# Double-buffering the three-way bf16 split of the Q/K projections, with the second buffer set in the attention-output storage

A Trainium2 kernel in raw Bass, reviewed for correctness before it was run.

## The reference

~~~python
import numpy as np
import jax
import jax.numpy as jnp
def _softmax(x, axis=-1):
    return jax.nn.softmax(x, axis=axis)
def _gelu(x):
    return jax.nn.gelu(x, approximate=True)
def _silu(x):
    return jax.nn.silu(x)
def _sigmoid(x):
    return jax.nn.sigmoid(x)
def _layernorm(x, axis=-1, eps=1e-05):
    m = jnp.mean(x, axis=axis, keepdims=True)
    v = jnp.var(x, axis=axis, keepdims=True)
    return (x - m) / jnp.sqrt(v + eps)
def _scatter_add(tgt, idx, src, axis=0):
    return tgt.at[idx].add(src)
def _segment_sum(src, seg, n):
    return jax.ops.segment_sum(src, seg, n)
kernel_name = 'mk_seq_postln_d1_jaxref_r8_ae1b4d'
def setup_inputs(seed: int=0):
    np.random.seed(seed)
    _w = jnp.asarray
    def _L0_attn_setup():
        import jax, jax.numpy as jnp
        import numpy as np
        D_MODEL = 256
        H = 16
        D_K = D_MODEL // H
        key = jax.random.key(seed)
        ks = jax.random.split(key, 9)
        b, n, d = (2, 256, D_MODEL)
        s = 1.0 / np.sqrt(d)
        return {'x': jax.random.normal(ks[0], (b, n, d), jnp.float32), 'Wq': jax.random.normal(ks[1], (d, d), jnp.float32) * s, 'bq': jax.random.normal(ks[2], (d,), jnp.float32) * 0.01, 'Wk': jax.random.normal(ks[3], (d, d), jnp.float32) * s, 'bk': jax.random.normal(ks[4], (d,), jnp.float32) * 0.01, 'Wv': jax.random.normal(ks[5], (d, d), jnp.float32) * s, 'bv': jax.random.normal(ks[6], (d,), jnp.float32) * 0.01, 'Wo': jax.random.normal(ks[7], (d, d), jnp.float32) * s, 'bo': jax.random.normal(ks[8], (d,), jnp.float32) * 0.01}
    _L0_attn_in = _L0_attn_setup()
    def _L0_ffn_setup():
        import jax, jax.numpy as jnp
        import numpy as np
        B, S, H = (1, 128, 256)
        F = 128
        E = 16
        K = 2
        NS = 1
        ROUTE_SCALE = 1.0
        key = jax.random.key(seed)
        ks = jax.random.split(key, 8)
        def w(k, shape, fan_in):
            return jax.random.normal(k, shape, jnp.float32) * fan_in ** (-0.5)
        return {'hidden_states': jax.random.normal(ks[0], (B, S, H), jnp.float32), 'gate_w': w(ks[1], (H, E), H), 'expert_bias': jnp.zeros((E,), jnp.float32), 'shared_gate_w': w(ks[2], (H, F * NS), H), 'shared_up_w': w(ks[3], (H, F * NS), H), 'shared_down_w': w(ks[4], (F * NS, H), F * NS), 'experts_gate_up': w(ks[5], (E, H, 2 * F), H), 'experts_down': w(ks[6], (E, F, H), F)}
    _L0_ffn_in = _L0_ffn_setup()
    _d = {'L0_attn_x': _L0_attn_in['x'], 'L0_attn_Wq': _L0_attn_in['Wq'], 'L0_attn_bq': _L0_attn_in['bq'], 'L0_attn_Wk': _L0_attn_in['Wk'], 'L0_attn_bk': _L0_attn_in['bk'], 'L0_attn_Wv': _L0_attn_in['Wv'], 'L0_attn_bv': _L0_attn_in['bv'], 'L0_attn_Wo': _L0_attn_in['Wo'], 'L0_attn_bo': _L0_attn_in['bo'], 'L0_ffn_gate_w': _L0_ffn_in['gate_w'], 'L0_ffn_expert_bias': _L0_ffn_in['expert_bias'], 'L0_ffn_shared_gate_w': _L0_ffn_in['shared_gate_w'], 'L0_ffn_shared_up_w': _L0_ffn_in['shared_up_w'], 'L0_ffn_shared_down_w': _L0_ffn_in['shared_down_w'], 'L0_ffn_experts_gate_up': _L0_ffn_in['experts_gate_up'], 'L0_ffn_experts_down': _L0_ffn_in['experts_down']}
    _x0 = _d['L0_attn_x']
    _d['L0_attn_x'] = jax.random.normal(jax.random.fold_in(jax.random.key(seed), 1), (4, 1024, 256), dtype=_x0.dtype)
    del _x0
    return _d
def reference(L0_attn_x, L0_attn_Wq, L0_attn_bq, L0_attn_Wk, L0_attn_bk, L0_attn_Wv, L0_attn_bv, L0_attn_Wo, L0_attn_bo, L0_ffn_gate_w, L0_ffn_expert_bias, L0_ffn_shared_gate_w, L0_ffn_shared_up_w, L0_ffn_shared_down_w, L0_ffn_experts_gate_up, L0_ffn_experts_down):
    def _L0_attn_ref(x, Wq, bq, Wk, bk, Wv, bv, Wo, bo):
        import jax, jax.numpy as jnp
        import numpy as np
        D_MODEL = 256
        H = 16
        D_K = D_MODEL // H
        b, n, d = x.shape
        h, dk = (H, D_K)
        def split_heads(t):
            return t.reshape(b, n, h, dk).transpose(0, 2, 1, 3)
        q = split_heads(x @ Wq + bq)
        k = split_heads(x @ Wk + bk)
        v = split_heads(x @ Wv + bv)
        scores = jnp.einsum('bhqd,bhkd->bhqk', q, k) / jnp.sqrt(jnp.float32(dk))
        causal = jnp.tril(jnp.ones((n, n), dtype=bool))
        scores = jnp.where(causal[None, None], scores, -jnp.inf)
        attn = jax.nn.softmax(scores, axis=-1)
        out = jnp.einsum('bhqk,bhkd->bhqd', attn, v)
        out = out.transpose(0, 2, 1, 3).reshape(b, n, d)
        return out @ Wo + bo
    def _L0_ffn_ref(hidden_states, gate_w, expert_bias, shared_gate_w, shared_up_w, shared_down_w, experts_gate_up, experts_down):
        import jax, jax.numpy as jnp
        import numpy as np
        B, S, H = (1, 128, 256)
        F = 128
        E = 16
        K = 2
        NS = 1
        ROUTE_SCALE = 1.0
        b, s, h = hidden_states.shape
        x = hidden_states.reshape(-1, h)
        T = x.shape[0]
        router_logits = (x @ gate_w).astype(jnp.float32)
        scores = jax.nn.sigmoid(router_logits)
        _, selected = jax.lax.top_k(scores + expert_bias[None, :], K)
        top_scores = jnp.take_along_axis(scores, selected, axis=1)
        top_scores = top_scores / (top_scores.sum(-1, keepdims=True) + 1e-20)
        top_scores = top_scores * ROUTE_SCALE
        shared = jax.nn.silu(x @ shared_gate_w) * (x @ shared_up_w) @ shared_down_w
        comb = jnp.zeros((T, E), jnp.float32).at[jnp.arange(T)[:, None], selected].add(top_scores)
        routed = jnp.zeros_like(x)
        for e in range(E):
            gu = x @ experts_gate_up[e]
            g, u = jnp.split(gu, 2, axis=-1)
            routed = routed + comb[:, e:e + 1] * (jax.nn.silu(g) * u @ experts_down[e])
        return (shared + routed).reshape(b, s, h)
    x = L0_attn_x
    x = _layernorm(x + _L0_attn_ref(x, L0_attn_Wq, L0_attn_bq, L0_attn_Wk, L0_attn_bk, L0_attn_Wv, L0_attn_bv, L0_attn_Wo, L0_attn_bo), axis=-1)
    x = _layernorm(x + _L0_ffn_ref(x, L0_ffn_gate_w, L0_ffn_expert_bias, L0_ffn_shared_gate_w, L0_ffn_shared_up_w, L0_ffn_shared_down_w, L0_ffn_experts_gate_up, L0_ffn_experts_down), axis=-1)
    return x
_drawn_inputs = setup_inputs
def setup_inputs(seed=0):
    import zlib
    import numpy as np
    out = dict(_drawn_inputs(seed))
    spreads = {'L0_ffn_expert_bias': (0.0, 0.1)}
    factors = {'L0_attn_bq': 8.0, 'L0_attn_bk': 8.0}
    for name, (base, spread) in spreads.items():
        noise = np.random.default_rng([zlib.crc32(name.encode()), seed]).standard_normal(out[name].shape)
        drawn = base * np.exp(spread * noise) if base else spread * noise
        out[name] = jnp.asarray(drawn.astype(out[name].dtype))
    for name, factor in factors.items():
        out[name] = (out[name] * factor).astype(out[name].dtype)
    return out
~~~

## The kernel before

This version passed the check below.

Parts that the change does not touch are left out, as marked.

~~~python
from contextlib import ExitStack
import numpy as np
import concourse.bass as bass
from concourse import mybir
F32 = mybir.dt.float32
BF16 = mybir.dt.bfloat16
I32 = mybir.dt.int32
U32 = mybir.dt.uint32
ALU = mybir.AluOpType
ACT = mybir.ActivationFunctionType
AX = mybir.AxisListType
CONSTANTS = 7
P = 128
B, N, D = 4, 1024, 256
H, DK = 16, 16
DC = D // P
GH = 4
GROUPS = H // GH
GW = GH * DK
STEPS = B * GROUPS
CH = 512
HALVES = N // CH
CT = CH // P
NT = N // P
TILES = B * NT
E, F, TOPK = 16, 128, 2
EPS = 1e-5
NEG = -1e30
PRODUCTS = [(0, 0), (0, 1), (1, 0), (0, 2), (2, 0), (1, 1)]
KS = len(PRODUCTS) * DK
KM = KS + 3
UNITS = [(qc, kt) for qc in range(HALVES) for kt in range(CT * (qc + 1))]
NU = len(UNITS)
DIAG = [u for u, (qc, kt) in enumerate(UNITS) if kt >= CT * qc]
PSLOTS = 3
MAXES = []
for qt in range(NT):
    for half in range(qt // CT + 1):
        w = min(CH, (qt + 1) * P - half * CH)
        heads = 4 if w == P else 2 if w == 2 * P else 1
        MAXES += [(qt, h, heads, half, w) for h in range(0, GH, heads)]
NM = len(MAXES)
NM0 = sum(m[0] < CT for m in MAXES)
STACKS = 3
RING = [4, 5, 7]
# ... lines 46 to 48 left out
STEP = """
# ... lines 50 to 61 left out
TURN_AFTER = 3
ORDER = attention_order()
RING_USERS = [item for item in ORDER if item[0] in ("max", "turn_max", "turn_out")]
# ... lines 65 to 83 left out
EARLY = [("max", n) for n in range(NM)]
EARLY.insert(NM0 + TURN_AFTER, ("turn_max", 0))
EARLY_BANKS = [6, 7]
EARLY_CHUNKS = 3
# ... lines 88 to 93 left out
CHUNKS = B * HALVES
SPLIT = (5, 3)
SECTIONS = len(SPLIT)
SEC_TILES = [CT * c for c in SPLIT]
SEC_BLOCKS = [t * TOPK + E for t in SEC_TILES]
SEC_PAIRS = [n // 2 for n in SEC_BLOCKS]
CHUNK_AT, TILE_AT, BLOCK_AT, PAIR_AT = [[sum(of[:g]) for g in range(SECTIONS + 1)]
                                        for of in (SPLIT, SEC_TILES, SEC_BLOCKS, SEC_PAIRS)]
MOST_TILES, MOST_BLOCKS = max(SEC_TILES), max(SEC_BLOCKS)
PAIRS = PAIR_AT[SECTIONS]
ROW = D + 4
TRASH = TOPK * TILES * P
TRASHES = 12
ZSLOTS = 8
ZS = 6
def fills():
    parts = []
    for g in range(SECTIONS):
        n = 0
        while n < SEC_BLOCKS[g]:
            at = (BLOCK_AT[g] + n) % TRASHES
            size = min(TRASHES - at, SEC_BLOCKS[g] - n)
            parts.append((g, n, at, size))
            n += size
    return parts
FILLS = fills()
def wait_count(eng, sem, value):
# ... lines 121 to 126 left out
def staggered(eng, stages, count, base=0, turns=None, until=None, beside=None):
    lag = max(b for b, _ in stages)
    def turn(t, k2, r):
        for behind, stage in stages:
            if isinstance(t, int) and not base <= t - behind < base + count:
                continue
            stage(t - behind, k2 + (r - behind) // 2, (r - behind) % 2)
    low, high = turns or (base, base + count + lag)
    start = max(base + lag + 2, low)
    start += start % 2
    end = min(base + count, high, until or high) // 2 * 2
    if start >= end:
        start = end = high
    for t in range(low, start):
        turn(t, t // 2, t % 2)
    if start < end:
        with eng.Fori(start // 2, end // 2) as j:
            turn(2 * j, j, 0)
            turn(2 * j + 1, j, 1)
    for t in range(end, high):
        turn(t, t // 2, t % 2)
        if beside is not None:
            beside(t)
def build(nc, x, xT, Wq, bq, Wk, bk, Wv, bv, Wo, bo, gate_w, expert_bias, sg_w, su_w, sd_w, gu_w, down_w, out):
    with ExitStack() as ctx:
        def sb(name, shape, dt):
            return ctx.enter_context(nc.sbuf_tensor(name, shape, dt))
        def sem(name):
            return ctx.enter_context(nc.semaphore(name))
        def dram(name, shape, dt):
            return nc.dram_tensor(name, shape, dt, kind="Internal").ap()
# ... lines 158 to 160 left out
        ps = ctx.enter_context(nc.psum_tensor("ps", [P, 8, CH], F32))
# ... lines 162 to 186 left out
        y_ids = y_rows_all[:, :, D:ROW].bitcast(I32)
        a_all = sb("a_all", [P, NT, STEPS, GW], F32)
        sh_all = a_all[:, :, :, :].rearrange("p a b c -> p (a b c)").rearrange("p (t d) -> p t d", d=D)
        stacks = sb("stacks", [P, 2, 2, GH, N], BF16)
        yT_all = stacks[:, :, :, :, :].rearrange("p a b c d -> p (a b c d)").bitcast(F32) \
            .rearrange("p (c t) -> p c t", c=DC)
        work = sb("work", [P, 8208], F32)
        def piece(at, *dims):
            n = int(np.prod(dims))
            v = work[:, at:at + n]
# ... lines 197 to 215 left out
        MASK_AT = GH * N + TRASHES * ROW
        wide_mask = wgu[:, :, :, :].rearrange("p e c n -> p (e c n)")[:, MASK_AT:MASK_AT + CH]
        def masked_by_vector(n):
            qt, h0, heads, half, w = MAXES[n]
            return half == qt // CT and heads == 1
        stack_loaded = [sem(f"stack_loaded{r}") for r in range(STACKS)]
        def load_stacks(sp, i, r, low=0, high=len(PRODUCTS)):
            for n, (qp, kp) in list(enumerate(PRODUCTS))[low:high]:
                for s, (dst, part) in enumerate(((qs, qp), (ks, kp))):
                    sp.dma_start(dst[r][n * DK:(n + 1) * DK],
# ... lines 226 to 228 left out
        vg = [held.enter_context(nc.sbuf_tensor(f"vg{r}", [P, NT, GH, 32], F32)) for r in range(2)]
        vg.append(work[:, 6144:7168].rearrange("p (t h e) -> p t h e", t=NT, h=GH))
        oT = [held.enter_context(nc.sbuf_tensor(f"oT{r}", [P, CH], F32)) for r in range(2)]
        mT = [held.enter_context(nc.sbuf_tensor(f"mT{r}", [3 * GH, CH], BF16)) for r in range(2)]
        recip = held.enter_context(nc.sbuf_tensor("recip", [P, CT, GH], F32))
        m_neg = held.enter_context(nc.sbuf_tensor("m_neg", [P, NT, GH], F32))
        m_neg_late = held.enter_context(nc.sbuf_tensor("m_neg_late", [P, CT, GH], F32))
        m_rest = held.enter_context(nc.sbuf_tensor("m_rest", [P, NT, GH], F32))
        m_parts = held.enter_context(nc.sbuf_tensor("m_parts", [P, NT, 3, GH], BF16))
# ... lines 238 to 248 left out
        def piece_scores(pe, i, r, n, bank):
            qt, h0, heads, half, w = MAXES[n]
            for m in range(heads):
                dst = ps[:, bank, m * w:(m + 1) * w]
                diag = half == qt // CT and not masked_by_vector(n)
                mm = pe.matmul(dst, qs[r][0:KS, h0 + m, qt * P:(qt + 1) * P],
                               ks[r][0:KS, h0 + m, half * CH:half * CH + w], start=True, stop=not diag)
                if diag:
                    mm = pe.matmul(dst[:, w - P:w], ident_b[:, :], mask_b[:, :], start=False, stop=True)
# ... lines 258 to 265 left out
        def piece_maximum(dve, i, n, bank):
            qt, h, heads, half, w = MAXES[n]
            dst = m_neg[:, qt, h:h + heads] if half == 0 else m_neg_late[:, qt - CT, h:h + heads]
            if masked_by_vector(n):
                scores = ps[:, bank, 0:w]
                wait_apart(dve, score_max_ready, NM * i + n + 1, dve_waited)
                dve.tensor_tensor_reduce(out=scores, in0=scores, in1=wide_mask[:, CH - w:], scale=-1.0, scalar=-NEG,
                                         op0=ALU.add, op1=ALU.min, accum_out=dst).then_inc(reduced, 1)
                return
            dve.wait_ge(score_max_ready, NM * i + n + 1)
# ... lines 276 to 281 left out
        def max_parts(dve, i, qc):
# ... lines 283 to 293 left out
            dve.tensor_tensor(m_rest[:, tiles, :], m_neg[:, tiles, :], m_parts[:, tiles, 0, :],
                              ALU.subtract).then_inc(m_step, 1)
            dve.wait_ge(m_step, done + 2)
            dve.tensor_copy(m_parts[:, tiles, 1, :], m_rest[:, tiles, :]).then_inc(m_step, 1)
            dve.wait_ge(m_step, done + 3)
            dve.tensor_tensor(m_parts[:, tiles, 2, :], m_rest[:, tiles, :], m_parts[:, tiles, 1, :],
                              ALU.subtract).then_inc(m_ready[qc], 1)
        def load_max(sp, i, r, qc):
            sp.wait_ge(mT_copied[qc], i + 1)
            for part in range(3):
                sp.dma_start(qs[r][KS + part:KS + part + 1, :, qc * CH:(qc + 1) * CH],
                             mT[qc][part * GH:(part + 1) * GH, :]).then_inc(m_loaded[qc], 16)
        attnT = [piece(2048 + 1024 * r, DC, CH) for r in range(2)]
        xr = [piece(at, CT, D) for at in (7168, 1024, 4096, 0)]
        x_loaded = [sem(f"x_loaded{r}") for r in range(len(xr))]
        xb_ready = sem("xb_ready")
# ... lines 310 to 313 left out
        def add_bias(pool, c):
            r = c % len(xr)
            pool.wait_ge(x_loaded[r], 16 * (c // len(xr)) + 16)
            for t in range(CT):
                pool.tensor_tensor(xr[r][:, t, :], xr[r][:, t, :], bo_all[:, :], ALU.add).then_inc(xb_ready, 1)
        def copy_attn(act, c):
            act.wait_ge(aT_ready, c + 1)
            wait_count(act, wo_ready, 2 * c - 2)
            act.activation(attnT[c % 2], ps[:, 0:2, :], ACT.Copy).then_inc(aT_copied, 1)
        def turn_attn(pe, c):
            b, half = divmod(c, HALVES)
            wait_count(pe, aT_copied, c)
            for h in range(DC):
                groups = slice(b * GROUPS + h * GROUPS // DC, b * GROUPS + (h + 1) * GROUPS // DC)
                for t in range(CT):
                    mm = pe.transpose(ps[:, h, t * P:(t + 1) * P],
                                      a_all[:, half * CT + t, groups, :].rearrange("p g e -> p (g e)"),
                                      ident[:, :])
            mm.then_inc(aT_ready, 1)
        with ExitStack() as c1:
            xt = [piece(at, DC, CH) for at in (0, 1024, 7168)]
            rest = [piece(2048 + 512 * t, CH) for t in range(4)]
            parts = [piece(4096 + 768 * t, 768).bitcast(BF16).rearrange("p (r t) -> p r t", r=3) for t in range(4)]
            xt_loaded = [sem(f"xt_loaded{i}") for i in range(3)]
            proj_ready = [sem(f"proj_ready{t}") for t in range(4)]
            hi_ready = sem("hi_ready")
            rest_ready = [sem(f"rest_ready{t}") for t in range(4)]
            mid_ready = sem("mid_ready")
            lo_ready = sem("lo_ready")
            stored = [sem(f"stored{t}") for t in range(4)]
            v_ready = [sem(f"v_ready{i}") for i in range(2)]
            v_copied = [sem(f"v_copied{i}") for i in range(2)]
            big_loaded = sem("big_loaded")
            xT_v = xT.rearrange("(c p) t -> p c t", p=P)
            blank = wgu[:, :, :, :].rearrange("p e c n -> p (e c n)")[:, GH * N:GH * N + TRASHES * ROW] \
                .rearrange("p (b d) -> p b d", d=ROW)
            blank_ready = sem("blank_ready")
            def project_sync(sp):
                def load(c):
                    wait_count(sp, v_ready[1], c - 2)
                    sp.dma_start(xt[c % 3], xT_v[:, :, c * CH:(c + 1) * CH]).then_inc(xt_loaded[c % 3], 16)
                def store(c, stack):
                    b, half = divmod(c, HALVES)
                    if stack is not None:
                        for t in range(4):
                            sp.wait_ge(stored[t], 16 * HALVES)
                    for t in range(4):
                        sp.wait_ge(lo_ready, c * 4 + t + 1)
                        sp.dma_start(
                            qk_parts[t // 2, :, b * D + (t % 2) * P:b * D + (t % 2 + 1) * P, half * CH:(half + 1) * CH]
                            .rearrange("r p t -> p r t"), parts[t]).then_inc(stored[t], 16)
                        if stack is not None:
                            load_stacks(sp, stack, stack, t * len(PRODUCTS) // 4, (t + 1) * len(PRODUCTS) // 4)
                for c in range(3):
                    load(c)
                for c in range(CHUNKS):
                    if c == CHUNKS - 1:
                        load_max(sp, 0, 0, 0)
                    elif c + 3 < CHUNKS:
                        load(c + 3)
                    store(c, {2: 0, 4: 1}.get(c))
            def project_gpsimd(pool):
                pool.memset(ident[:, :], 0.0).then_inc(const_zeroed, 1)
                pool.memset(ident_b[:, :], 0.0).then_inc(const_zeroed, 1)
                pool.memset(mask_b[:, :], 0.0).then_inc(const_zeroed, 1)
                pool.memset(wide_mask, 0.0).then_inc(const_zeroed, 1)
                pool.memset(before_b[:, :], 0.0).then_inc(const_zeroed, 1)
                pool.memset(ones_b[:, :], 1.0).then_inc(const_zeroed, 1)
                pool.memset(minus_half[:, :], -0.5).then_inc(const_zeroed, 1)
                pool.wait_ge(const_zeroed, 7)
                pool.affine_select(out=ident[:, :], in_=ident[:, :], compare_op=ALU.not_equal, fill=1.0, base=0,
                                   pattern=[[-1, P]], channel_multiplier=1).then_inc(const_ready, 1)
                pool.affine_select(out=ident_b[:, :], in_=ident_b[:, :], compare_op=ALU.not_equal, fill=1.0, base=0,
# ... lines 387 to 394 left out
                pool.wait_ge(blank_ready, 1)
                pool.iota(blank[:, :, D:ROW].bitcast(I32), [[P, TRASHES], [0, ROW - D]], base=TRASH,
                          channel_multiplier=1).then_inc(blank_ready, 1)
                for r in range(2):
                    pool.memset(vg[r][:, :, :, DK:32], 1.0).then_inc(ones_ready, 1)
                pool.iota(iota_e[:, :], [[1, E]], base=0, channel_multiplier=0,
                          allow_small_or_imprecise_dtypes=True).then_inc(const_ready, 1)
                pool.iota(iota_blk[:, :], [[1, MOST_BLOCKS]], base=0, channel_multiplier=0,
                          allow_small_or_imprecise_dtypes=True).then_inc(const_ready, 1)
                def low(c, b, half):
                    for t in range(4):
                        pool.wait_ge(mid_ready, c * 4 + t + 1)
                        pool.tensor_tensor(parts[t][:, 2, :], rest[t], parts[t][:, 1, :],
                                           ALU.subtract).then_inc(lo_ready, 1)
                staggered(pool, [(0, low)], CHUNKS, turns=(0, 4))
                for i in range(2):
                    pool.wait_ge(v_copied[i], HALVES)
                values(pool, 0, 0)
                staggered(pool, [(0, low)], CHUNKS, turns=(4, CHUNKS))
            def project_scalar(act):
                for i, (w, bias) in enumerate(((Wq, bq), (Wk, bk))):
                    act.dma_start(wqk[:, i], w.rearrange("(c p) n -> p c n", p=P)).then_inc(wqk_loaded[i], 16)
                    act.dma_start(bqk[:, i], bias).then_inc(bqk_loaded, 16)
                act.dma_start(wv[:, :, :], Wv.rearrange("(c p) n -> p c n", p=P)).then_inc(wv_loaded, 16)
                act.dma_start(bv_all[:, :], bv.partition_broadcast(P)).then_inc(bv_loaded, 16)
                act.dma_start(bo_all[:, :], bo.partition_broadcast(P)).then_inc(big_loaded, 16)
                act.dma_start(ebias[:, :], expert_bias.partition_broadcast(P)).then_inc(big_loaded, 16)
                act.dma_start(wo[:, :, :], Wo.rearrange("(c p) n -> p c n", p=P)).then_inc(big_loaded, 16)
                act.dma_start(gate[:, :, :], gate_w.rearrange("(c p) n -> p c n", p=P)).then_inc(big_loaded, 16)
                act.dma_start(wsg[:, :, :], sg_w.rearrange("(c p) n -> p c n", p=P)).then_inc(big_loaded, 16)
                act.dma_start(wsu[:, :, :], su_w.rearrange("(c p) n -> p c n", p=P)).then_inc(big_loaded, 16)
                act.dma_start(wsd[:, :], sd_w).then_inc(big_loaded, 16)
                act.dma_start(wdn[:, :, :], down_w.rearrange("e p n -> p e n")).then_inc(big_loaded, 16)
                act.wait_ge(bqk_loaded, 32)
                def high(c, t):
                    act.wait_ge(proj_ready[t], c + 1)
                    wait_count(act, stored[t], 16 * c)
                    act.activation(parts[t][:, 0, :], ps[:, t, :], ACT.Identity,
                                   bias=bqk[:, t // 2, t % 2:t % 2 + 1]).then_inc(hi_ready, 1)
                def middle(c, t):
                    act.wait_ge(rest_ready[t], c + 1)
                    act.activation(parts[t][:, 1, :], rest[t], ACT.Copy).then_inc(mid_ready, 1)
                def split(c, b, half):
                    high(c, 0)
                    for t in range(1, 4):
                        high(c, t)
                        middle(c, t - 1)
                    middle(c, 3)
                staggered(act, [(0, split)], CHUNKS)
            def project_vector(dve):
                for r in range(STACKS):
                    dve.memset(ks[r][KS:KM], 1.0).then_inc(ones_ready, 1)
                dve.wait_ge(bqk_loaded, 32)
                dve.wait_ge(bv_loaded, 16)
                def early(c, g):
                    for k in early_share(c, g):
                        what, n = EARLY[k]
                        if k == 0:
                            dve.wait_ge(const_ready, CONSTANTS)
                        if what == "max":
                            piece_maximum(dve, 0, n, EARLY_BANKS[k % 2])
                            if n == NM0 - 1:
                                max_parts(dve, 0, 0)
                        else:
                            copy_maxima(dve, 0, 0, EARLY_BANKS[k % 2])
                def take(c, b, half):
                    for t in range(4):
                        if isinstance(c, int):
                            early(c, t)
                        dve.wait_ge(hi_ready, c * 4 + t + 1)
                        dve.scalar_tensor_tensor(rest[t], ps[:, t, :], bqk[:, t // 2, t % 2:t % 2 + 1],
                                                 parts[t][:, 0, :], ALU.add, ALU.subtract)\
                            .then_inc(rest_ready[t], 1)
                    for i in range(2):
                        dve.wait_ge(v_ready[i], c + 1)
                        for j in range(2):
                            tile = half * CT + 2 * i + j
                            ins = dve.tensor_tensor(
                                v_all[:, bass.ds(b * GROUPS, GROUPS), tile, :],
                                ps[:, 4 + i, j * D:(j + 1) * D].rearrange("p (g e) -> p g e", g=GROUPS),
                                bv_all[:, :].rearrange("p (g e) -> p g e", g=GROUPS), ALU.add)
                        ins.then_inc(v_copied[i], 1)
                        if isinstance(c, int):
                            early(c, 4 + i)
                staggered(dve, [(0, take)], CHUNKS, until=CHUNKS - 4)
            def project_tensor(pe):
                def early(c, g):
                    for k in early_share(c, g):
# ... lines 483 to 491 left out
                        else:
                            turn_maxima(pe, 0, 0, EARLY_BANKS[k % 2])
                def project(c, b, half):
                    pe.wait_ge(xt_loaded[c % 3], 16 * (c // 3) + 16)
                    for t in range(4):
# ... lines 497 to 518 left out
                for c in range(CHUNKS):
                    project(c, c // HALVES, c % HALVES)
                for t in range(4):
                    pe.wait_ge(rest_ready[t], CHUNKS)
            probs = piece(0, PSLOTS * GH, CH)
            SCORE_BANK, OUT_BANK = 0, 6
            blank_stored = sem("blank_stored")
# ... lines 526 to 533 left out
            blk = c1.enter_context(nc.Block())
            @blk.sync
            def _(sp):
                project_sync(sp)
                def step(i, r, more=True, load=True):
                    load_max(sp, i, r, 1)
                    if more:
                        if load:
                            wait_count(sp, pv_done, NU * i)
                            load_stacks(sp, i + 2, (r + 2) % STACKS)
                        load_max(sp, i + 1, (r + 1) % STACKS, 0)
                step(0, 0)
                for t in range(4):
                    sp.wait_ge(stored[t], 16 * CHUNKS)
                sp.wait_ge(blank_ready, 2)
                for i in range(1, 14):
                    step(i, i % STACKS)
                    if i <= len(FILLS):
                        g, n, at, size = FILLS[i - 1]
                        sp.dma_start(y_sorted[g][n * P:(n + size) * P, :]
                                     .rearrange("(b p) d -> p b d", p=P), blank[:, at:at + size, :]).then_inc(blank_stored, 16)
                step(14, 14 % STACKS, load=False)
                step(15, 15 % STACKS, more=False)
                sp.dma_start(xr[0], x_v[:, 0:CT, :]).then_inc(x_loaded[0], 16)
                sp.wait_ge(blank_stored, 16 * len(FILLS))
            @blk.gpsimd
            def _(pool):
# ... lines 561 to 566 left out
                    pool.affine_select(out=blk_, in_=blk_, compare_op=ALU.is_ge, fill=0.0, base=0,
                                       pattern=[[0, GH], [1, P]], channel_multiplier=-1).then_inc(masked, 1)
                def step(i, r, more=True):
                    for u in DIAG[:CT]:
                        mask(i, u)
                    if more:
                        wait_count(pool, pv_done, NU * (i - 1))
                        values(pool, i + 1, (r + 1) % STACKS)
                    for u in DIAG[CT:]:
                        mask(i, u)
                def clear_third():
                    for t in (2, 3):
                        pool.wait_ge(stored[t], 16 * CHUNKS)
                    pool.memset(vg[2][:, :, :, DK:32], 1.0).then_inc(ones_ready, 1)
                step(0, 0)
                clear_third()
                for i in range(1, STACKS + 1):
                    step(i, i % STACKS)
                with pool.Fori(1, 4) as j:
                    for q in range(STACKS):
                        step(STACKS * j + q + 1, (q + 1) % STACKS)
                step(13, 13 % STACKS)
                step(14, 14 % STACKS)
                step(15, 15 % STACKS, more=False)
                pool.wait_ge(big_loaded, 16 * 8)
                add_bias(pool, 0)
            @blk.scalar
            def _(act):
                project_scalar(act)
                def exp(i, u):
                    off = CH - unit_width(u)
                    s = (u % PSLOTS) * GH
                    if isinstance(i, int) and i == 0 and u == 1:
                        act.wait_ge(lo_ready, 4 * CHUNKS)
                    if isinstance(i, int) and i == 0 and u == 2:
                        for t in range(4):
                            act.wait_ge(stored[t], 16 * CHUNKS)
                    wait_count(act, pv_done, NU * i + u - PSLOTS + 1)
                    for pair in range(2):
                        act.wait_ge(score_ready, 2 * (NU * i + u) + pair + 1)
                        act.activation(probs[:, s + 2 * pair:s + 2 * pair + 2, off:CH],
                                       ps[:, SCORE_BANK + 2 * pair:SCORE_BANK + 2 * pair + 2, off:CH],
                                       ACT.Exp, scale=float(DK) ** -0.5).then_inc(exp_done, 1)
                def copy_out(i, qc):
                    act.wait_ge(pv_done, NU * i + (CT if qc == 0 else NU))
                    wait_count(act, oT_ready, 2 * i + qc - 1)
                    act.activation(oT[qc][:, :], ps[:, OUT_BANK, :], ACT.Copy).then_inc(o_copied, 1)
                def step(i, prev=True):
                    for u in range(NU):
# ... lines 616 to 628 left out
            def _(dve):
                project_vector(dve)
                def normalise(i, qc):
# ... lines 632 to 635 left out
                    dve.wait_ge(recip_ready, 2 * i + qc + 1)
                    dve.tensor_tensor(a_all[:, qc * CT:(qc + 1) * CT, bass.ds(i, 1), :]
                                      .rearrange("p t a (h e) -> p (t a) h e", e=DK), o[:, :, :, 0:DK],
                                      recip[:, :, :].unsqueeze(3).broadcast_to((P, CT, GH, DK)), ALU.mult)\
# ... lines 640 to 642 left out
                    for item in ORDER:
                        what, n, _ = item
                        if item not in RING_USERS or not present(item, first, last):
                            continue
                        if what == "max":
                            piece_maximum(dve, i + 1, n, ring_bank(item))
                            if n == NM0 - 1:
                                max_parts(dve, i + 1, 0)
                        elif what == "turn_max":
                            copy_maxima(dve, i + 1 - n, n, ring_bank(item))
                        else:
                            normalise(i - n, n)
                step(0, first=True)
                with dve.Fori(1, STEPS - 1) as i:
                    step(i)
                step(STEPS - 1, last=True)
                normalise(STEPS - 1, 1)
            @blk.tensor
            def _(pe):
                project_tensor(pe)
                def scores(i, r, u, pair):
                    qc, kt = UNITS[u]
                    off = CH - unit_width(u)
                    if pair == 0 and kt == 0:
                        pe.wait_ge(m_loaded[qc], 48 * i + 48)
# ... lines 668 to 746 left out
        with ExitStack() as c3:
            def small(name, shape, dt=F32):
                return c3.enter_context(nc.sbuf_tensor(name, shape, dt))
            res = [piece(at, CT, D) for at in (6144, 5120)]
            stats = small("stats", [P, CT, 6])
            moments = [small(f"moments{r}", [P, CT, 2]) for r in range(2)]
# ... lines 753 to 759 left out
            TE = MOST_TILES * E
            def by_tile(words, at, g):
                return words[:, at:at + SEC_TILES[g] * E].rearrange("p (t e) -> p t e", e=E)
            picks = small("picks", [P, TOPK * TE])
            pick = [[by_tile(picks, TE * j, g) for j in range(TOPK)] for g in range(SECTIONS)]
# ... lines 765 to 776 left out
            pick_b = small("pick_b", [P, MOST_TILES + 1, E], BF16)
            ys = [piece(2 * ROW * r, 2, ROW) for r in range(2)]
            ysT = [piece(1040 + 512 * r, DC, 2, P) for r in range(2)]
            gx = [piece(2064 + 256 * r, 2, F) for r in range(2)]
            hx = [piece(2576 + 256 * r, 2, F) for r in range(2)]
            hxT = [piece(3088 + 256 * r, 2, P) for r in range(2)]
            home = small("home", [P, 2 * PAIRS], U32)
            zg = [piece(3600 + 512 * r, TOPK, D) for r in range(ZSLOTS)]
            acc_all = stacks[:, :, :, :, :].rearrange("p a b c d -> p (a b c d)").bitcast(F32) \
                .rearrange("p (t d) -> p t d", d=D)
# ... lines 787 to 842 left out
            RS = 4 + 2 * CT
            y_rows = [y_sorted[g].rearrange("(n p) d -> p n d", p=P) for g in range(SECTIONS)]
            z_tiles = z_back[0:TRASH, :].rearrange("(j t p) d -> p t j d", j=TOPK, p=P)
            LAST_FROM = PAIR_AT[1] + 6
            SENT_BEFORE = 16
            COUNT_BANK = 7
            PARTS = [(c, 0, CT) for c in range(CHUNKS - 1)] + [(CHUNKS - 1, 0, CT // 2), (CHUNKS - 1, CT // 2, CT)]
            blk = c3.enter_context(nc.Block())
            @blk.sync
            def _(sp):
# ... lines 853 to 883 left out
                for u in range(TILE_AT[1], TILES):
                    load_z(u)
                for c, low, high in PARTS[-2:]:
                    sp.wait_ge(normed, CT * c + high)
                    sp.dma_start(o_v[:, c * CT + low:c * CT + high, :], acc[c][:, low:high, :])\
                        .then_inc(out_stored[c], 16)
                for c in range(CHUNKS):
                    sp.wait_ge(out_stored[c], 16 * sum(part[0] == c for part in PARTS))
            @blk.gpsimd
            def _(pool):
                def deviation(c):
                    r = c % 2
                    pool.wait_ge(moments_ready, CT * c + CT)
                    pool.tensor_scalar(rstd[r][:, :], moments[r][:, :, 1], EPS, None, ALU.add).then_inc(rstd_step, 1)
                    pool.tensor_scalar(shift[r], shift[r], -1.0, None, ALU.mult).then_inc(rstd_step, 1)
                    pool.wait_ge(rstd_step, 3 * c + 2)
                    pool.tensor_tensor(rstd[r][:, :], rstd[r][:, :], minus_half[:, :], ALU.pow).then_inc(rstd_step, 1)
                    pool.wait_ge(rstd_step, 3 * c + 3)
                    pool.tensor_tensor(shift[r], shift[r], rstd[r][:, :], ALU.mult).then_inc(rstd_ready, 1)
                def write_ids(j, low, high):
                    pool.iota(y_ids[:, low:high, :], [[P, high - low], [0, ROW - D]], base=(j * TILES + low) * P,
                              channel_multiplier=1).then_inc(ids_written, 1)
                def scatter(g, i):
# ... lines 907 to 923 left out
                def second_deviation(k):
                    c, low, high = PARTS[k]
                    dev, to = rstd2[c][:, low:high], shift2[c][:, low:high]
                    pool.wait_ge(moments2_ready, CT * c + high)
                    pool.tensor_scalar(dev, moments2[c][:, low:high, 1], EPS, None, ALU.add).then_inc(rstd2_step, 1)
                    pool.tensor_scalar(to, to, -1.0, None, ALU.mult).then_inc(rstd2_step, 1)
                    pool.wait_ge(rstd2_step, 3 * k + 2)
                    pool.tensor_tensor(dev, dev, minus_half[:, low:high], ALU.pow).then_inc(rstd2_step, 1)
                    pool.wait_ge(rstd2_step, 3 * k + 3)
                    pool.tensor_tensor(to, to, dev, ALU.mult).then_inc(rstd2_ready, 1)
# ... lines 934 to 940 left out
                SCATTERS = [TOPK * t for t in SEC_TILES]
# ... lines 942 to 952 left out
            def _(act):
# ... lines 954 to 959 left out
                def copy_y(c):
                    act.wait_ge(yT_ready, c + 1)
                    act.activation(yT_all[:, :, c * CH:(c + 1) * CH], ps[:, 4:6, :], ACT.Copy).then_inc(yT_copied, 1)
                def exp(c):
                    act.wait_ge(logit_ready, c + 1)
# ... lines 965 to 1014 left out
            def _(dve):
# ... lines 1016 to 1031 left out
                def route(c):
                    tiles = bass.ds(c * CT, CT)
                    dve.wait_ge(enl_ready, c + 1)
                    dve.tensor_scalar(biased[:, :, :], enl[:, :, :], 1.0, None, ALU.add).then_inc(route_step, 1)
                    dve.wait_ge(route_step, RS * c + 1)
                    dve.reciprocal(scores_all[:, tiles, :], biased[:, :, :]).then_inc(route_step, 1)
# ... lines 1038 to 1057 left out
                def pick_experts(g):
                    dve.wait_ge(route_step, RS * CHUNK_AT[g + 1])
                    T = SEC_TILES[g]
# ... lines 1061 to 1064 left out
                    link(dve.memset(pick_b[:, T:T + 1, :], 0.0))
                    dve.tensor_tensor(pick_b[:, 0:T, :], pick[g][0], pick[g][1], ALU.add).then_inc(picked, 1)
                def weights(g):
                    prod, top_g, sum_g = run[g][0], top_s[g], sum_s[g]
# ... lines 1069 to 1115 left out
                def shared_add(c):
                    for i in range(2):
# ... lines 1118 to 1120 left out
                        dve.tensor_tensor(sh_all[:, tiles, :], y_all[:, tiles, :],
                                          ps[:, 2 + i, :].rearrange("p (t d) -> p t d", d=D),
                                          ALU.add).then_inc(shared_done, 1)
                def take_home(n, k2, r):
                    dve.wait_ge(ys_loaded[r], 16 * k2 + 16)
# ... lines 1126 to 1136 left out
                def combine(u):
# ... lines 1138 to 1140 left out
                    dve.scalar_tensor_tensor(a[:, t, :], z[:, 0, :], weight[:, 0, u:u + 1], sh_all[:, u, :],
                                             ALU.mult, ALU.add).then_inc(first_added, 1)
                    dve.wait_ge(first_added, u + 1)
                    dve.scalar_tensor_tensor(a[:, t, :], z[:, 1, :], weight[:, 1, u:u + 1], a[:, t, :],
                                             ALU.mult, ALU.add).then_inc(both_added, 1)
                    dve.wait_ge(both_added, u + 1)
                    dve.bn_stats(stats2[:, t, :], a[:, t, :]).then_inc(stats2_ready, 1)
# ... lines 1148 to 1192 left out
            def _(pe):
# ... lines 1194 to 1274 left out
                def down(n, k2, r):
# ... lines 1276 to 1281 left out
                    mm.then_inc(z_ready, 1)
                def shared_turns(low, high):
                    staggered(pe, [(0, shared_gate_up), (1, shared_down)], CHUNKS, turns=(low, high))
                for t in range(CHUNKS + 1):
# ... lines 1286 to 1319 left out
_INS = ["x", "xT", "Wq", "bq", "Wk", "bk", "Wv", "bv", "Wo", "bo", "gate_w", "expert_bias", "sg_w", "su_w", "sd_w",
        "gu_w", "down_w"]
def kernel(**inputs):
# ... lines 1323 to 1336 left out
    for name in _INS:
        a = _np.ascontiguousarray(given[name])
        arrays[f"in_{name}"] = a
        args.append(nc.dram_tensor(f"in_{name}", a.shape, _mybir.dt.from_np(a.dtype), kind="ExternalInput").ap())
    args.append(nc.dram_tensor("out_0", (B, N, D), _mybir.dt.float32, kind="ExternalOutput").ap())
# ... lines 1342 to 1345 left out
~~~

## The change

The projection phase splits each Q/K chunk into three bf16 parts and stores them to DRAM. Until now each `parts[t]` tile had to be stored before ScalarE could start the next chunk. The change gives `parts` two sets, chosen by chunk parity: one in `work`, the other in the first 3072 words of `a_all`, which is idle until attention writes its outputs. `stored` becomes one semaphore per set and tile, later waits are narrowed to the set whose bytes they reuse, and the second stack load moves from chunk 4 to chunk 5, so that DRAM stores overlap with the next chunk's split.

~~~diff
--- before.py
+++ after.py
@@ -332,16 +332,19 @@
             mm.then_inc(aT_ready, 1)
         with ExitStack() as c1:
             xt = [piece(at, DC, CH) for at in (0, 1024, 7168)]
             rest = [piece(2048 + 512 * t, CH) for t in range(4)]
-            parts = [piece(4096 + 768 * t, 768).bitcast(BF16).rearrange("p (r t) -> p r t", r=3) for t in range(4)]
+            a_words = a_all[:, :, :, :].rearrange("p a b c -> p (a b c)")
+            parts = [[words.bitcast(BF16).rearrange("p (r t) -> p r t", r=3) for words in of] for of in
+                     ([piece(4096 + 768 * t, 768) for t in range(4)],
+                      [a_words[:, 768 * t:768 * t + 768] for t in range(4)])]
             xt_loaded = [sem(f"xt_loaded{i}") for i in range(3)]
             proj_ready = [sem(f"proj_ready{t}") for t in range(4)]
             hi_ready = sem("hi_ready")
             rest_ready = [sem(f"rest_ready{t}") for t in range(4)]
             mid_ready = sem("mid_ready")
             lo_ready = sem("lo_ready")
-            stored = [sem(f"stored{t}") for t in range(4)]
+            stored = [[sem(f"stored{k}_{t}") for t in range(4)] for k in range(2)]
             v_ready = [sem(f"v_ready{i}") for i in range(2)]
             v_copied = [sem(f"v_copied{i}") for i in range(2)]
             big_loaded = sem("big_loaded")
             xT_v = xT.rearrange("(c p) t -> p c t", p=P)
@@ -355,14 +358,15 @@
                 def store(c, stack):
                     b, half = divmod(c, HALVES)
                     if stack is not None:
                         for t in range(4):
-                            sp.wait_ge(stored[t], 16 * HALVES)
+                            for k in range(HALVES):
+                                sp.wait_ge(stored[k][t], 16)
                     for t in range(4):
                         sp.wait_ge(lo_ready, c * 4 + t + 1)
                         sp.dma_start(
                             qk_parts[t // 2, :, b * D + (t % 2) * P:b * D + (t % 2 + 1) * P, half * CH:(half + 1) * CH]
-                            .rearrange("r p t -> p r t"), parts[t]).then_inc(stored[t], 16)
+                            .rearrange("r p t -> p r t"), parts[c % 2][t]).then_inc(stored[c % 2][t], 16)
                         if stack is not None:
                             load_stacks(sp, stack, stack, t * len(PRODUCTS) // 4, (t + 1) * len(PRODUCTS) // 4)
                 for c in range(3):
                     load(c)
@@ -370,9 +374,9 @@
                     if c == CHUNKS - 1:
                         load_max(sp, 0, 0, 0)
                     elif c + 3 < CHUNKS:
                         load(c + 3)
-                    store(c, {2: 0, 4: 1}.get(c))
+                    store(c, {2: 0, 5: 1}.get(c))
             def project_gpsimd(pool):
                 pool.memset(ident[:, :], 0.0).then_inc(const_zeroed, 1)
                 pool.memset(ident_b[:, :], 0.0).then_inc(const_zeroed, 1)
                 pool.memset(mask_b[:, :], 0.0).then_inc(const_zeroed, 1)
@@ -403,9 +407,9 @@
                           allow_small_or_imprecise_dtypes=True).then_inc(const_ready, 1)
                 def low(c, b, half):
                     for t in range(4):
                         pool.wait_ge(mid_ready, c * 4 + t + 1)
-                        pool.tensor_tensor(parts[t][:, 2, :], rest[t], parts[t][:, 1, :],
+                        pool.tensor_tensor(parts[half][t][:, 2, :], rest[t], parts[half][t][:, 1, :],
                                            ALU.subtract).then_inc(lo_ready, 1)
                 staggered(pool, [(0, low)], CHUNKS, turns=(0, 4))
                 for i in range(2):
                     pool.wait_ge(v_copied[i], HALVES)
@@ -425,22 +429,22 @@
                 act.dma_start(wsu[:, :, :], su_w.rearrange("(c p) n -> p c n", p=P)).then_inc(big_loaded, 16)
                 act.dma_start(wsd[:, :], sd_w).then_inc(big_loaded, 16)
                 act.dma_start(wdn[:, :, :], down_w.rearrange("e p n -> p e n")).then_inc(big_loaded, 16)
                 act.wait_ge(bqk_loaded, 32)
-                def high(c, t):
+                def high(c, b, half, t):
                     act.wait_ge(proj_ready[t], c + 1)
-                    wait_count(act, stored[t], 16 * c)
-                    act.activation(parts[t][:, 0, :], ps[:, t, :], ACT.Identity,
+                    wait_count(act, stored[half][t], 16 * b)
+                    act.activation(parts[half][t][:, 0, :], ps[:, t, :], ACT.Identity,
                                    bias=bqk[:, t // 2, t % 2:t % 2 + 1]).then_inc(hi_ready, 1)
-                def middle(c, t):
+                def middle(c, half, t):
                     act.wait_ge(rest_ready[t], c + 1)
-                    act.activation(parts[t][:, 1, :], rest[t], ACT.Copy).then_inc(mid_ready, 1)
+                    act.activation(parts[half][t][:, 1, :], rest[t], ACT.Copy).then_inc(mid_ready, 1)
                 def split(c, b, half):
-                    high(c, 0)
+                    high(c, b, half, 0)
                     for t in range(1, 4):
-                        high(c, t)
-                        middle(c, t - 1)
-                    middle(c, 3)
+                        high(c, b, half, t)
+                        middle(c, half, t - 1)
+                    middle(c, half, 3)
                 staggered(act, [(0, split)], CHUNKS)
             def project_vector(dve):
                 for r in range(STACKS):
                     dve.memset(ks[r][KS:KM], 1.0).then_inc(ones_ready, 1)
@@ -462,9 +466,9 @@
                         if isinstance(c, int):
                             early(c, t)
                         dve.wait_ge(hi_ready, c * 4 + t + 1)
                         dve.scalar_tensor_tensor(rest[t], ps[:, t, :], bqk[:, t // 2, t % 2:t % 2 + 1],
-                                                 parts[t][:, 0, :], ALU.add, ALU.subtract)\
+                                                 parts[half][t][:, 0, :], ALU.add, ALU.subtract)\
                             .then_inc(rest_ready[t], 1)
                     for i in range(2):
                         dve.wait_ge(v_ready[i], c + 1)
                         for j in range(2):
@@ -542,10 +546,11 @@
                             wait_count(sp, pv_done, NU * i)
                             load_stacks(sp, i + 2, (r + 2) % STACKS)
                         load_max(sp, i + 1, (r + 1) % STACKS, 0)
                 step(0, 0)
-                for t in range(4):
-                    sp.wait_ge(stored[t], 16 * CHUNKS)
+                for k in range(HALVES):
+                    for t in range(4):
+                        sp.wait_ge(stored[k][t], 16 * B)
                 sp.wait_ge(blank_ready, 2)
                 for i in range(1, 14):
                     step(i, i % STACKS)
                     if i <= len(FILLS):
@@ -575,9 +580,9 @@
                     for u in DIAG[CT:]:
                         mask(i, u)
                 def clear_third():
                     for t in (2, 3):
-                        pool.wait_ge(stored[t], 16 * CHUNKS)
+                        pool.wait_ge(stored[0][t], 16 * B)
                     pool.memset(vg[2][:, :, :, DK:32], 1.0).then_inc(ones_ready, 1)
                 step(0, 0)
                 clear_third()
                 for i in range(1, STACKS + 1):
@@ -599,9 +604,9 @@
                     if isinstance(i, int) and i == 0 and u == 1:
                         act.wait_ge(lo_ready, 4 * CHUNKS)
                     if isinstance(i, int) and i == 0 and u == 2:
                         for t in range(4):
-                            act.wait_ge(stored[t], 16 * CHUNKS)
+                            act.wait_ge(stored[0][t], 16 * B)
                     wait_count(act, pv_done, NU * i + u - PSLOTS + 1)
                     for pair in range(2):
                         act.wait_ge(score_ready, 2 * (NU * i + u) + pair + 1)
                         act.activation(probs[:, s + 2 * pair:s + 2 * pair + 2, off:CH],
@@ -651,8 +656,10 @@
                         elif what == "turn_max":
                             copy_maxima(dve, i + 1 - n, n, ring_bank(item))
                         else:
                             normalise(i - n, n)
+                for t in range(4):
+                    dve.wait_ge(stored[1][t], 16 * B)
                 step(0, first=True)
                 with dve.Fori(1, STEPS - 1) as i:
                     step(i)
                 step(STEPS - 1, last=True)
~~~

## The check

The check is the build for the chip, then a run in the instruction-level simulator with its race detector on. The run must end, and the outputs must be finite and agree with the reference within bounds. The ways it can end:

A. it passes
B. a data race: two accesses to the same memory (SBUF, PSUM or DRAM) that nothing orders, a PSUM bank conflict among them
C. a semaphore race: a wait that different increments can meet, or an increment or clear that is not ordered with a wait and can change what the wait sees
D. deadlock or hang: instructions wait on each other for ever, whether the build finds the cycle, the simulator stops, or the run times out
E. NaN or inf turns up in an output or on the way
F. wrong values: finite, but they differ from the reference by more than the check allows
G. a read of memory that was never written or still holds another tile's data, or an access out of bounds
H. the build refuses the kernel: no space, an operand or instruction that the hardware rules do not allow, or a check of the builder such as low-precision accumulation
I. the chip stops the program with an error

## The review, before the run

**`rest[t]`, least trusted.** The change doubles `parts`, but `rest = [piece(2048 + 512 * t, CH) for t in range(4)]` stays single. Three engines touch it:
- VectorE writes it in `take`, after `dve.wait_ge(hi_ready, c * 4 + t + 1)`.
- ScalarE reads it in `middle`.
- GpSimd reads it in `low`, after `pool.wait_ge(mid_ready, c * 4 + t + 1)`.

VectorE must not write chunk c+1 into `rest[t]` before `low(c, t)` has read chunk c. `take` has no wait on `lo_ready`.

Before the change the order was indirect. `high(c+1, t)` waited for `stored[t]` at 16(c+1). Chunk c's store had been issued only after `sp.wait_ge(lo_ready, c * 4 + t + 1)`. So `hi_ready` for c+1 implied that `low(c, t)` was done.

Now `high` waits for `stored[half][t]` at `16 * b`. For chunk 1, b = 0, so there is no wait. For chunk 2 the value is 16 on `stored[0][t]`, which is chunk 0's store and says nothing of `low(1, t)`. In general the wait covers chunk c-1 when VectorE is about to overwrite chunk c's `rest`.

Other possible edges:
- ScalarE's program order puts `middle(c, 3)` before `high(c+1, 0)`. This orders ScalarE's own read, and `low` runs after `middle`, so GpSimd stays free.
- `xt` loads run about three chunks ahead, so they reach back only to much older `lo_ready` counts.
- The visible tail of `project_tensor` waits on `rest_ready`, a VectorE signal. The hidden lines of `project` had no reason to wait on `lo_ready`.
- The `early` work begins in the last chunks and orders nothing at chunk 1.

The overlap is also likely in time. GpSimd runs memsets, selects and iotas before its first `low`. Meanwhile ScalarE can finish `split(0)` and enter `high(1, 0)`, and VectorE then overwrites `rest[0]`. Later, `values(pool, 0, 0)` delays GpSimd again between chunks 3 and 4. A detector sees a VectorE write and a GpSimd read of the same SBUF words with no order. The low part would also be computed from the wrong chunk.

**`parts`, both sets.** Safe. `high(c)` waits for the store two chunks earlier, and c = 2b + half gives exactly b earlier stores per set. `half` is a Python int inside `Fori`, so the list index works.

**`stored` counts.** Four stores per set and tile give 64 = `16 * B`, matching every final wait. Only one store per semaphore is in flight, because the next store follows `high`'s wait. The wait for 16 at c = 5 was already met at c = 2.

**`a_all` reuse.** Set 1 covers words 0..3071, tiles 0 to 2. `normalise` is the first attention write there, and VectorE now waits for `stored[1][t]` at `16 * B` before `step(0, first=True)`. The stores need nothing that VectorE does after this point: `load_max(sp, 0, 0, 0)` depends on the early copy already in `project_vector`. No deadlock.

**`probs` and `vg[2]`.** Slot 2 is words 4096..6143 and `vg[2]` is 6144..7167, so they overlap only set 0 (4096..7167). The narrowed waits on `stored[0]` suffice. Slot 1 overlaps `rest` and still waits for `lo_ready` at 32.

**DRAM.** Stacks 0, 1 and 2 belong to batch 0, whose two chunks are awaited at c = 2. Later stacks follow the full wait on all eight semaphores.

**Build.** The new views are contiguous fp32 slices bitcast to bf16, 1536 elements as 3 × 512. There is no new SBUF, and four more semaphores; the total is not visible.

**Numerics.** The split arithmetic is unchanged.

Chances: A 6%, B 86%, C 2%, D 1%, E 0.5%, F 3%, G 0.5%, H 1%, I 0%.

Forecast: B.

## The result

The version failed with a data race.

~~~text
RaceCondition: Single-core race (core 0)
WRITE(work) without proper synchronization with prior op READ(work) which is Pool instruction #24, but this WRITE is only synchronized with Pool instructions through #4.
Prior Instruction I-531 :  PL TensorTensor wait:S[mid_ready]>=1 out=[dt.bfloat16@work_set+9216:[[16416, 128], [1, 512]]] in=[dt.float32@work_set+2048:[[8208, 128], [1, 512]], dt.bfloat16@work_set+8704:[[16416, 128], [1, 512]]] op=AluOpType.subtract  update:S[lo_ready]++1
Current Instruction I-1511 : DVE TensorScalarPtr wait:S[hi_ready]>=5 out=[dt.float32@work_set+2048:[[8208, 128], [1, 512]]] in=[dt.float32@ps_set:[[4096, 128], [1, 512]], dt.float32@bqk_set:[[4, 128], [1, 1]], dt.bfloat16@a_all_set:[[16384, 128], [1, 512]]] op0=AluOpType.add reverse0=False op1=AluOpType.subtract reverse1=False apply_transpose=False is_tensor_scalar_addr=False is_scalar_tensor_tensor=True is_tensor_tensor_scan=False negate_second_output=False  update:S[rest_ready0]++1
~~~

## The repair

A later version passed the same check. Against the failing version:

~~~diff
--- before.py
+++ after.py
@@ -460,18 +460,19 @@
                             if n == NM0 - 1:
                                 max_parts(dve, 0, 0)
                         else:
                             copy_maxima(dve, 0, 0, EARLY_BANKS[k % 2])
                 def take(c, b, half):
                     for t in range(4):
                         if isinstance(c, int):
                             early(c, t)
                         dve.wait_ge(hi_ready, c * 4 + t + 1)
+                        wait_count(dve, lo_ready, c * 4 + t - 3)
                         dve.scalar_tensor_tensor(rest[t], ps[:, t, :], bqk[:, t // 2, t % 2:t % 2 + 1],
                                                  parts[half][t][:, 0, :], ALU.add, ALU.subtract)\
                             .then_inc(rest_ready[t], 1)
                     for i in range(2):
                         dve.wait_ge(v_ready[i], c + 1)
                         for j in range(2):
                             tile = half * CT + 2 * i + j
                             ins = dve.tensor_tensor(
                                 v_all[:, bass.ds(b * GROUPS, GROUPS), tile, :],
~~~

## Why

**The fault.** The change gives `parts` two sets but leaves `rest = [piece(2048 + 512 * t, CH) for t in range(4)]` with one buffer per `t`. VectorE writes `rest[t]` in `take`, ScalarE reads it in `middle`, and GpSimd reads it in `low`. Chunk c+1's write must come after chunk c's `low` read, but the wait that guards that write in `take` is on `hi_ready`.

**How the order existed before.** No line stated it; a chain through the store supplied it. `high(c, t)` ran after `wait_count(act, stored[t], 16 * c)`. The store of chunk c-1 was issued only after `sp.wait_ge(lo_ready, c * 4 + t + 1)`, taken at c-1. So `hi_ready` at 4c+t+1 implied that `low(c-1, t)` had finished.

**How the change cut it.** The wait became `wait_count(act, stored[half][t], 16 * b)`.
- For chunk 1, b is 0, so no store is required at all.
- For chunk 2, the value 16 on `stored[0][t]` proves only chunk 0's store, while the `rest[t]` being overwritten was read by `low(1, t)`.

From chunk 1 on, the guard reaches one chunk too far back for `rest`. It reaches exactly far enough for `parts`.

**The message, decoded.**
- The Pool instruction waits `mid_ready>=1`. Since the wait is `c * 4 + t + 1`, this is c = 0, t = 0. It reads fp32 offset 2048, which is `rest[0]`. It writes bf16 offset 9216, which is 2·4096 + 2·512, plane 2 of `parts[0][0]`.
- The VectorE instruction waits `hi_ready>=5`, so c = 1, t = 0. It writes the same `rest[0]` and reads offset 0 of `a_all`, plane 0 of `parts[1][0]`.
- VectorE's knowledge of Pool stops at #4, while the read is #24. No semaphore path connects the two.

ScalarE's read of `rest` is not at issue. `middle(c, 3)` precedes `high(c+1, 0)` in ScalarE's program, so `hi_ready` covers it.

**The repair.** It is one line, `wait_count(dve, lo_ready, c * 4 + t - 3)`. After `low(c-1, t)` the count is 4(c-1)+t+1, which equals 4c+t-3. For c = 1, t = 0 the wait is for 1, the increment of the very instruction in the message. In the printed code only `low` increments `lo_ready`, in Pool's program order, so the count names the right read. For c = 0 the values are -3 to 0 and nothing needs to be awaited.

This is a cure: it adds the missing edge for every chunk. It closes no cycle: the repaired version ran to the end, and `low(c-1, t)` needs `middle(c-1, t)`, which ScalarE reaches before `high(c, 0)`.

**What the repair leaves alone.** The second set in `a_all`, the split `stored` semaphores, the narrowed waits, VectorE's wait before `step(0, first=True)` and the move of stack 1 to chunk 5 are all unchanged by the repair. The repaired version passes with them.

**Not settled.** The message names one pair, so races at later chunks follow from reading only. The message shows a missing order; it does not show that the accesses overlapped in time or that a value was wrong. Which line Pool instruction #4 is cannot be counted with certainty, and the body of `wait_count` is left out.

## On a chip

It could do harm on a chip: the page "Trainium Architecture — The Big Picture" of the Trainium skill says the engines run in parallel and synchronise only through semaphores. If VectorE got ahead, GpSimd would subtract chunk c's middle part from chunk c+1's `rest[t]` and store a wrong low part with no error. Whether the timing on a chip lets that happen was not run.

## The review in hindsight

The review was right in letter and cause, and it predicted the reported pair: VectorE's write of `rest[0]` for chunk 1 against GpSimd's read for chunk 0. The deciding step was to ask what had ordered a buffer the change did not touch. It rebuilt the old chain ("`hi_ready` for c+1 implied that `low(c, t)` was done") and then put numbers into the new wait: "For chunk 1, b = 0, so there is no wait."

It also tried the other possible edges before concluding: ScalarE's program order, the `xt` loads and the early work. Its verdict that the rest of the change was safe is borne out by the one-line repair.

One claim went further than the evidence: "The overlap is also likely in time". The message shows only that no order exists, and the race argument did not need that claim.

## What to carry to other kernels

When a buffer is doubled and its wait is relaxed to two trips back, list every other buffer that the old wait protected through a chain of semaphores. For each one that stays single, check that its next write is still ordered after every reader of the previous trip, on every engine that reads it. Put the first trips' numbers into the new wait: a value of 0 at trip 1 means it orders nothing there.
